# A change to a kernel

A Trainium2 kernel in raw Bass. Each change is traced through the code before it is run; then its result is given, and at the end why.

## The inputs

The reference program's inputs, by name, type and shape:

~~~text
x: float32 [1536, 512]
src: int32 [26112]
dst: int32 [26112]
edge_type_2: int32 [26112]
edge_weight: float32 [26112]
L0_gnn_img_feats: float32 [64, 36, 1024]
L0_gnn_Wf: float32 [512, 256]
L0_gnn_bf: float32 [256]
L0_gnn_Wi: float32 [1024, 256]
L0_gnn_bi: float32 [256]
L0_gnn_Wa: float32 [256, 1]
L0_gnn_ba: float32 [1]
L0_gnn_Wn: float32 [512, 512]
L0_gnn_bn: float32 [512]
L0_gnn_Wim: float32 [1024, 512]
L0_gnn_bim: float32 [512]
L0_gnn_Wap: float32 [1024, 512]
L0_gnn_bap: float32 [512]
L1_gnn_basis1: float32 [30, 512, 512]
L1_gnn_att1: float32 [2, 30]
L1_gnn_gate_w1: float32 [2, 512, 1]
L1_gnn_root1: float32 [512, 512]
L1_gnn_bias1: float32 [512]
L1_gnn_basis2: float32 [30, 512, 512]
L1_gnn_att2: float32 [2, 30]
L1_gnn_gate_w2: float32 [2, 512, 1]
L1_gnn_root2: float32 [512, 512]
L1_gnn_bias2: float32 [512]
L2_gnn_W1: float32 [512, 512]
L2_gnn_b1: float32 [512]
L2_gnn_Ws: float32 [4, 512, 512]
L2_gnn_bs: float32 [4, 512]
L2_gnn_eps: float32 [5]
L3_gnn_weight: float32 [512, 512]
L3_gnn_bias: float32 [512]
~~~

## The kernel

This version passes the check below. Parts that the changes do not touch are left out, as marked.

~~~python
import concourse.bass as bass
from concourse import mybir
from contextlib import ExitStack
F32, F16, BF16 = mybir.dt.float32, mybir.dt.float16, mybir.dt.bfloat16
I32 = mybir.dt.int32
ALU, ACT, AX = mybir.AluOpType, mybir.ActivationFunctionType, mybir.AxisListType
P = 128
N, D = 1536, 512
NT = N // P
E = 26112
ET = E // P
EC = ET + 4
ER = ET // 2
W = 16
NW = N // W
STEP = 3
MOST = -(-ET // STEP)
TW = W * 2 * NT
AWW = W * NT
REL = 4
RING = 3
CHUNKS_OF = {1: 8, 2: 8, 3: 4, 4: 4, 5: 4, 6: 4, 7: 4, 8: 0}
V_OF = {1: 0, 3: 1, 4: 2, 5: 3, 6: 4, 7: 5}
NORM_OF = {0: 0, 2: 1, 7: 2, 8: 3}
R_OF = {n: r for r, n in NORM_OF.items()}
BB_COUNT = {3: 3, 4: 4, 5: 4, 6: 5, 7: 5, 8: 6}
MEASURED = (0, 2, 4, 5, 6, 7)
N_SMALL = 5 + 4
LO_BY = 4096.0
RG, PJ = 36, 256
FAR = 1000.0
def tick(r, i):
    return NT * r + i + 1
def program(nc, ins, out):
    with ExitStack() as ctx:
        def sb(name, shape, dt):
            return ctx.enter_context(nc.sbuf_tensor(name, shape, dt))
        def sem(name):
            return ctx.enter_context(nc.semaphore(name))
        adj = sb("adj", [P, 3, NT, N], F16)
        hs = sb("hs", [P, 2, 2, NT, D], F16)
        xt = sb("xt", [P, NT, 4, P], F32)
        ident = sb("ident", [P, P], F32)
        ident16 = sb("ident16", [P, P], F16)
        psum = ctx.enter_context(nc.psum_tensor("psum", [P, 8, 512], F32))
        hflat = hs[:, :, :, :, :].rearrange("p a b c d -> p (a b c d)")
        wb = sb("wb", [P, 2, 4, D], F32)
# ... lines 48 to 66 left out
        def part(buf, byte, shape, dt=F32):
            n = 1
            for d in shape:
                n *= d
            v = buf[:, byte // 2:(byte + n * 4) // 2].bitcast(dt)
            if len(shape) == 1:
                return v
            names = "abcd"[:len(shape)]
            return v.rearrange(f"p ({' '.join(names)}) -> p {' '.join(names)}", **{k: n_ for k, n_ in zip(names, shape)})
        H1 = 2 * NT * D * 2
        wim = part(hflat, 0, [8, D])
# ... lines 78 to 85 left out
        wf = wb[:, 0, :, 0:PJ]
        adj_flat = [adj[:, m, :, :].rearrange("p j n -> p (j n)") for m in range(3)]
        logit_t = part(adj_flat[2], 0, [N])
        LOGIT = (2, 3, 7)
        tanh = part(adj_flat[2], 0, [2, 4, 512])
        LOTS = 3 * 9 * 2
# ... lines 92 to 98 left out
        def squares_of(r):
            v = ua[:, :, :] if r - 1 in NORM_OF else kits[kit_of[r - 1]]["yb"]
            return v.bitcast(BF16)[:, :, 0:D]
        sup = part(hflat, 0, [NT, D])
        aw = part(adj[:, 1:3, :, :].rearrange("p m j n -> p (m j n)"), 0, [NT, N])
        xs_dram = [nc.dram_tensor(f"x{k}_scratch", [N, D], F32, kind="Internal").ap() for k in range(3)]
        as_dram = nc.dram_tensor("as_scratch", [P, NT * N], F16, kind="Internal").ap()
        ts_dram = nc.dram_tensor("ts_scratch", [P, NT * N], F16, kind="Internal").ap()
        wc_dram = [nc.dram_tensor(f"comb{k}_scratch", [8, P, D], F32, kind="Internal").ap() for k in range(2)]
        aw_dram = nc.dram_tensor("aw_scratch", [P, NT, N], F32, kind="Internal").ap()
        flat = hs[:, :, :, :, :].rearrange("p a b c d -> p (a b c d)")
        at = 0
        def lay(n, dt, shape_str=None, **kw):
            nonlocal at
            size = n * (2 if dt in (F16, BF16) else 4) // 2
            v = flat[:, at:at + size]
            at += size
            if dt != F16:
                v = v.bitcast(dt)
            return v.rearrange(shape_str, **kw) if shape_str else v
        erow_i = lay(4 * 256, I32, "p (a e) -> p a e", a=4)
        erow = lay(4 * 256, F32, "p (a e) -> p a e", a=4)
        ecol = lay(4 * EC, F32, "p (a t) -> p a t", a=4)
        krel = lay(2 * 2 * EC, F32, "p (b a t) -> p b a t", b=2, a=2)
        iota_s = lay(REL * TW, F16)
        onehot_s = lay(STEP * P, F32, "p (k s) -> p k s", k=STEP)
        onehot_s16 = onehot_s.rearrange("p k s -> p (k s)").bitcast(BF16).rearrange("p (k s h) -> p k h s", k=STEP, h=2)[:, :, 1, :]
        onehot_t = lay(STEP * TW, F16, "p (k c) -> p k c", k=STEP)
        onehot_w = lay(STEP * AWW, F32, "p (k c) -> p k c", k=STEP)
        basis = [flat[:, 0:4 * D * 2].bitcast(F32), lay(4 * D, F32)]
        for m in (1, 2):
            basis.append(adj[:, m, NT - 3:NT, :].rearrange("p j n -> p (j n)")[:, 0:4 * D * 2].bitcast(F32))
        FAR_CHUNKS = 52
        def basis_of(n):
            return (n + 1) % 4 if n < FAR_CHUNKS else (n + 1) % 2
        def nth_of(n):
            return len([m for m in range(n + 1) if basis_of(m) == basis_of(n)])
        def follower(n):
            return min([m for m in range(n + 1, 64) if basis_of(m) == basis_of(n)], default=None)
        aw_stage = xt[:, :, :, :].rearrange("p a b d -> p (a b d)")[:, 0:2 * NT * P].rearrange("p (k j d) -> p k j d", k=2, j=NT)
        span = lay(2 * 2 * NW, F32, "p (f h w) -> p f h w", f=2, h=2)
        spant = lay(2 * NW, F32, "p (h w) -> p h w", h=2)
# ... lines 141 to 147 left out
        rest = xt[:, :, :, :].rearrange("p a b d -> p (a b d)")[:, 2 * NT * P:]
        aw_row = rest[:, 0:N]
        erow_d = rest[:, N:N + 256]
        spare = wb[:, :, :, :].rearrange("p a b n -> p (a b n)")[:, 2 * NT * P:2 * NT * P + 2 * D].rearrange("p (k n) -> p k n", k=2)
        mixed = [ua[:, 0, :], ua[:, 1, :], spare[:, 0, :], spare[:, 1, :]]
        typed = wb[:, :, :, :].rearrange("p a b n -> p (a b n)").bitcast(F16)[:, 0:2 * 2 * NT * P].rearrange("p (k m j d) -> p k m j d", k=2, m=2, j=NT)
        assert at <= 2 * 2 * NT * D
        c_ready = sem("c_ready")
        edges_in = sem("edges_in")
        side_ps, side_out = sem("side_ps"), sem("side_out")
        erow_ready = sem("erow_ready")
        ecol_ps = sem("ecol_ps")
        keys_ready = sem("keys_ready")
        span_ready = sem("span_ready")
        spant_ps = sem("spant_ps")
        wcol_ready = sem("wcol_ready")
        wrow_ps = sem("wrow_ps")
        ranges_ready = sem("ranges_ready")
        onehot_ready = [sem(f"onehot_ready{k}") for k in range(STEP)]
        onehot_free = [sem(f"onehot_free{k}") for k in range(STEP)]
        krel_ready = sem("krel_ready")
        win_free = [sem(f"win_free{b}") for b in range(RING)]
        typed_summed = sem("typed_summed")
        row_out = sem("row_out")
        dve_done = sem("dve_done")
        weights = {k: sem("in_" + k) for k in ("wf", "wi", "img", "wim", "small", "wn", "wt", "wbm", "ts_out", "ts_in", "root", "l1a", "l1b", "aw", "att", "as_out", "as_in")}
        gin_in = [sem(f"gin_in{k}") for k in range(6)]
        bias_in = {}
        x_in = [sem(f"x_in{k}") for k in range(NT // 3)]
        tiny = sem("tiny_ready")
        x_ps, x_cp, x_sq = sem("x_ps"), sem("x_cp"), sem("x_sq")
        proj_ps, proj_cp = sem("proj_ps"), sem("proj_cp")
        imgt_ps, imgt_cp, ip_ps, pb_ready = sem("imgt_ps"), sem("imgt_cp"), sem("ip_ps"), sem("pbias_ready")
        tanh_ready, tanh_used = sem("tanh_ready"), sem("tanh_used")
        lt_ready, ln_ps, logit_ready, exp_ready, att_ready, att_ps, att_cp = [sem(x) for x in (
            "logit_t_ready", "logit_ps", "logit_ready", "exp_ready", "att_ready", "att_ps", "att_t_ready")]
        gt_ps, gt_ready, g2_ps, g2_ready = sem("gt_ps"), sem("gt_ready"), sem("g2_ps"), sem("g2_ready")
        seen_ps, seen_read = sem("attended_ps"), sem("attended_read")
        sq_ready, sq_used, col_read = sem("sq_ready"), sem("sq_used"), sem("colnorms_read")
        r2_col, r2_all, scale_ready = sem("rownorm_col"), sem("rownorm_all"), sem("scale_ready")
        u_ps, u_hi, u_lo = sem("u_ps"), sem("u_hi"), sem("u_lo")
        h1_ready, h1t_ps, h1t_cp = sem("h1_ready"), sem("h1t_ps"), sem("h1t_cp")
        acc_ps, acc_read = sem("acc_ps"), sem("acc_read")
        m_ps, m_cp = sem("m_ps"), sem("m_cp")
# ... lines 192 to 196 left out
        y_ready, y_out = sem("y_ready"), [sem(f"y_out{k}") for k in range(2)]
        res_in = [sem(f"res_in{k}") for k in range(2)]
        gate_ps, gate_cp, gate_t = sem("gate_rows_ps"), sem("gate_rows_cp"), sem("gate_cols_ps")
        gate_sig, gate_ready = sem("gate_sig"), sem("gate_ready")
        norm_ready = sem("norm_ready")
        lsm_neg, lsm_exp = sem("lsm_negmax"), sem("lsm_lnsum")
        basis_in = [sem(f"basis_in{k}") for k in range(4)]
        comb_out = [sem(f"comb_out{k}") for k in range(4)]
        act_done = sem("act_done")
        attw_ready = sem("attw_ready")
        bb_in = [sem(f"bb_in{k}") for k in range(2)]
        fin = sem("fin")
        block = ctx.enter_context(nc.Block())
        BLOCKS = N // P
        PER = P // W
        CH = 2 * 32
        side, by_window = [], {u: [] for u in range(NW)}
        for u in range(NW):
            here = []
            s, q = u // PER - 1, u % PER
            if s >= 0 and 1 <= q <= 3:
                here += [("turn", s, 2 * (q - 1)), ("turn", s, 2 * (q - 1) + 1)]
            if u == NW - 1:
                here += [("turn", BLOCKS - 1, n) for n in range(6)]
            if u % 3 != 2:
                n = 2 * (u // 3) + u % 3
                here.append(("basis", n // (CH // 2), n % (CH // 2)))
            for what in here:
                by_window[u].append((len(side),) + what)
                side.append(what)
        lot_of = {what: n for n, what in enumerate(side)}
        def evicted(w):
            return win_free[w % RING], w // RING + 2
        def staged_again(s):
            return lot_of[("turn", s - 2, 5)] + 1
        def side_copied(n):
            return n + 3
        win = [psum[:, 2 * b:2 * b + 2, :] for b in range(RING)]
        bases = [ins[f"L1_gnn_basis{l + 1}"].rearrange("b (j i) o -> (b j) (i o)", j=4) for l in range(2)]
        combs = [wc_dram[l].rearrange("j (c q) o -> q j c o", q=4) for l in range(2)]
        FIRST_BITS, STEPS_BITS = ET.bit_length(), MOST.bit_length()
        PACKED = ((NW * MOST) << (FIRST_BITS + STEPS_BITS)) + (ET << STEPS_BITS) + MOST
        def unpack(v):
            why = "packed from values within these bounds"
            return (nc.s_assert_within((v >> STEPS_BITS) & ((1 << FIRST_BITS) - 1), 0, ET - 1, skip_runtime_bounds_check_because=why),
                    nc.s_assert_within(v & ((1 << STEPS_BITS) - 1), 1, MOST, skip_runtime_bounds_check_because=why),
                    nc.s_assert_within(v >> (FIRST_BITS + STEPS_BITS), 0, NW * MOST, skip_runtime_bounds_check_because=why))
        @block.sync
        def _(sp):
            for a, name in enumerate(("src", "dst", "edge_type_2")):
                sp.dma_start(erow_i[0:ER, a, :], ins[name].rearrange("(r e) -> r e", e=256)).then_inc(edges_in, 16)
            sp.dma_start(erow[0:ER, 3, :], ins["edge_weight"].rearrange("(r e) -> r e", e=256)).then_inc(edges_in, 16)
            def load_chunk(n):
                l, c = n // (CH // 2), n % (CH // 2)
                sp.dma_start(basis[basis_of(n)][0:120, :], bases[l][:, c * (4 * D):(c + 1) * (4 * D)]).then_inc(basis_in[basis_of(n)], 16)
            for n in range(3):
                load_chunk(n)
            sp.wait_ge(ecol_ps, 1)
            sp.wait_ge(span_ready, 4)
            load_chunk(3)
            for n in range(CH):
                l, c = n // (CH // 2), n % (CH // 2)
                lot = lot_of[("basis", l, c)]
                if follower(n):
                    sp.wait_ge(side_ps, lot + 1)
                    load_chunk(follower(n))
                sp.wait_ge(side_out, side_copied(lot))
                for q in range(4):
                    sp.dma_start(combs[l][q, :, c, :], mixed[n % 4][32 * q:32 * q + 8, :]).then_inc(comb_out[n % 4], 16)
            sp.wait_ge(side_ps, len(side) - 5)
            def x_tile(src, i):
                return src[P * i:P * i + P, :]
            x3 = ins["x"].rearrange("(g k p) d -> g p k d", p=P, k=3)
            for g in range(NT // 3):
                if g == 3:
                    sp.wait_ge(side_ps, len(side))
                    sp.wait_ge(typed_summed, BLOCKS)
                    sp.dma_start(wf, ins["L0_gnn_Wf"].rearrange("(k p) n -> p k n", p=P)).then_inc(weights["wf"], 16)
                    sp.wait_ge(x_ps, 3 * (g - 2))
                    sp.wait_ge(x_sq, 3 * (g - 2))
                sp.dma_start(x_first[:, 3 * (g % 3):3 * (g % 3) + 3, :], x3[g]).then_inc(x_in[g], 16)
            small = [
                (bcol[:, 0:2], ins["L0_gnn_bf"].rearrange("(k p) -> p k", p=P)),
                (bcol[:, 2:4], ins["L0_gnn_bi"].rearrange("(k p) -> p k", p=P)),
                (bcol[:, 4:5], ins["L0_gnn_ba"].unsqueeze(0).broadcast_to([P, 1])),
                (wa_pad[:, :, 31:32], ins["L0_gnn_Wa"].rearrange("(k p) o -> p k o", p=P)),
                (epsc[:, 0:5], ins["L2_gnn_eps"].unsqueeze(0).broadcast_to([P, 5])),
            ]
            for l in range(2):
                for t in range(2):
                    small.append((gw[:, l, :, t], ins[f"L1_gnn_gate_w{l + 1}"][t].rearrange("(k p) o -> p (k o)", p=P)))
            for to, of in small:
                sp.dma_start(to, of, allow_slow_non_contiguous=True).then_inc(weights["small"], 16)
            assert len(small) == N_SMALL
            sp.wait_ge(side_out, side_copied(len(side) - 1))
            sp.dma_start(ts_dram, adj_flat[2]).then_inc(weights["ts_out"], 16)
            sp.dma_start(as_dram, adj_flat[0]).then_inc(weights["as_out"], 16)
            def bias(slot, k, of):
                sp.dma_start(kits[k]["bb"][:, slot, :], of.unsqueeze(0).broadcast_to([P, D])).then_inc(bb_in[slot], 16)
            sp.wait_ge(weights["ts_out"], 16)
            bias(0, 0, ins["L0_gnn_bn"])
            bias(1, 0, ins["L0_gnn_bim"])
            wap = ins["L0_gnn_Wap"].rearrange("(h k p) n -> h p k n", h=2, p=P)
            sp.wait_ge(proj_ps, 6)
            sp.dma_start(wb[:, 0, :, :], wap[0]).then_inc(weights["wt"], 16)
            sp.wait_ge(u_ps, tick(0, NT - 1))
            sp.dma_start(wb[:, 1, :, :], wap[1]).then_inc(weights["wbm"], 16)
            sp.wait_ge(h1_ready, NT)
            bias(0, 0, ins["L0_gnn_bap"])
            def norm_tiles(n, k, src, dst, early=None):
                for i in range(NT + 2):
                    if i == 2 and early:
                        early()
                    if i < NT:
                        if i >= 2:
                            sp.wait_ge(var_ready, tick(n, i - 2))
                        sp.dma_start(kits[k]["xin"][:, i % 2, :], x_tile(src, i)).then_inc(res_in[i % 2], 16)
                    if i >= 2:
                        sp.wait_ge(y_ready, tick(n, i - 2))
                        sp.dma_start(x_tile(dst, i - 2), kits[k]["yb"][:, i % 2, :]).then_inc(y_out[i % 2], 16)
            def relations(l):
                for t in range(2):
                    sp.dma_start(wb[:, t, :, :], wc_dram[l][4 * t:4 * t + 4].rearrange("j p o -> p j o")).then_inc(weights["l1" + "ab"[l]], 16)
            def roots(l):
                sp.dma_start(root, ins[f"L1_gnn_root{l + 1}"].rearrange("(k p) n -> p k n", p=P)).then_inc(weights["root"], 16)
            def first_of_l1():
                for k in range(4):
                    sp.wait_ge(comb_out[k], 64 * 17)
                sp.wait_ge(o_ps, tick(0, NT - 1))
                sp.wait_ge(acc_ps, tick(0, NT - 1))
                sp.wait_ge(g2_ps, 1)
                sp.wait_ge(weights["as_out"], 16)
                relations(0)
                roots(0)
                sp.wait_ge(o_read, tick(0, NT - 1))
                for l in range(2):
                    bias(l, 1, ins[f"L1_gnn_bias{l + 1}"])
            def gin_weights(l):
                r = 3 + l
                w_in = ins["L2_gnn_W1"] if l == 0 else ins["L2_gnn_Ws"][l - 1]
                sp.dma_start(wb[:, r % 2, :, :], w_in.rearrange("(k p) n -> p k n", p=P)).then_inc(gin_in[l], 16)
            def gin_bias(l):
                bias((3 + l) % 2, 2, ins["L2_gnn_b1"] if l == 0 else ins["L2_gnn_bs"][l - 1])
            norm_tiles(0, 0, ins["x"], xs_dram[0], early=first_of_l1)
            for k in range(2):
# ... lines 342 to 374 left out
        def _(pool):
            pool.memset(ident[:], 0.0).then_inc(c_ready, 1)
            pool.wait_ge(c_ready, 1)
            pool.affine_select(out=ident[:], in_=ident[:], compare_op=ALU.not_equal, fill=1.0, base=0,
                               pattern=[[-1, P]], channel_multiplier=1).then_inc(c_ready, 1)
            pool.wait_ge(c_ready, 2)
# ... lines 381 to 389 left out
            pool.memset(zeros, 0.0)
            pool.tensor_copy(ident16[:], ident[:])
            pool.memset(ones[:], 1.0)
            pool.memset(gw[:], 0.0)
# ... lines 394 to 401 left out
            pool.sem_inc(row_out, 16)
            pool.sem_inc(side_out, 2)
            pool.wait_ge(keys_ready, 1)
            for a in range(2):
# ... lines 406 to 418 left out
        def _(dve):
            n_dve = [0]
            def step(ins_):
                n_dve[0] += 1
                ins_.then_inc(dve_done, 1)
                dve.wait_ge(dve_done, n_dve[0])
# ... lines 425 to 469 left out
            dve.wait_ge(weights["att"], 16 * 16)
            step(dve.tensor_reduce(attm[0:120, :], ident[0:120, 0:120].rearrange("p (b j) -> p j b", j=4), AX.X, ALU.add))
            for l in range(2):
                for t in range(2):
# ... lines 474 to 487 left out
            def window(w):
                return dve.value_load(wrow_i[0:1, 0, w:w + 1], min_val=0, max_val=PACKED)
            def sum_types(s):
                for k in range(RING):
                    dve.wait_ge(*evicted(PER * s + PER - 1 - k))
                dve.tensor_tensor(adj[:, 0, :, P * s:P * s + P], typed[:, s % 2, 0, :, :], typed[:, s % 2, 1, :, :], ALU.add).then_inc(typed_summed, 1)
            dve.wait_ge(c_ready, 7)
            following = window(0)
# ... lines 496 to 513 left out
            def x_turned(tiles):
                for i in tiles:
                    if i == 6:
                        dve.wait_ge(row_out, 16 * (NT + 1))
                    dve.wait_ge(x_ps, i + 1)
                    dve.tensor_copy(xt[:, i, :, :].rearrange("p k n -> p (k n)"), psum[:, 6 + i % 2, :]).then_inc(x_cp, 1)
# ... lines 520 to 533 left out
            seen = [0]
            def column_max(bank, n_slots):
                seen[0] += 4 * n_slots
                dve.wait_ge(sq_used, seen[0])
                dve.tensor_reduce(scl[:, 3:4], psum[:, bank:bank + n_slots, :].rearrange("p b c -> p (b c)"), AX.X, ALU.max).then_inc(col_read, 1)
            def next_column_max(i, r):
                if i == 10 and r < 8:
                    column_max(2, 2 if r in (1, 2) else 1)
            def scale(bound2=None, bias_ap=None):
# ... lines 543 to 545 left out
                if bound2 is None:
                    n_r2[0] += 1
                    dve.wait_ge(r2_all, n_r2[0])
                    step(dve.tensor_scalar(scl[:, 6:7], scl[:, 3:4], scl[:, 5:6], 4.0, ALU.mult, ALU.mult))
                else:
                    step(dve.tensor_scalar(scl[:, 6:7], scl[:, 3:4], float(bound2), None, ALU.mult))
                if bias_ap is not None:
# ... lines 553 to 565 left out
            def norm_end(n, i, k, st, y):
                kit = kits[k]
                dve.wait_ge(std_ready, tick(n, i))
                step(dve.reciprocal(st[:, 9:10], st[:, 8:9]))
                if tick(n, i) > 2:
                    t = NT * n + i
                    dve.wait_ge(y_out[i % 2], 16 * (t // 2))
                if n < 3 and i >= 2:
                    dve.wait_ge(t_ps, tick(R_OF[n], i - 2))
                dve.tensor_scalar(kit["yb"][:, i % 2, :], y, st[:, 6:7], st[:, 9:10], ALU.subtract, ALU.mult).then_inc(y_ready, 1)
                dve.wait_ge(y_ready, tick(n, i))
# ... lines 577 to 650 left out
            def layernorm(n, i, k, y):
                st = lnst[:, i % 2, :]
                step(dve.bn_stats(st[:, 0:6], y))
                dve.bn_aggr(st[:, 6:8], st[:, 0:6]).then_inc(var_ready, 1)
                norm_end(n, i, k, st, y)
            kit = kits[1]
            for l in range(2):
                r = 1 + l
                scale(520.0 if l == 0 else None)
                dve.wait_ge(gate_sig, l + 1)
                dve.tensor_scalar(gates[:, 1, :, :], gates[:, 0, :, :], scl[:, 0:1], None, ALU.mult).then_inc(gate_ready, 1)
                dve.wait_ge(gate_ready, l + 1)
                for i in range(NT):
# ... lines 664 to 667 left out
                    x.then_inc(u_lo, 1)
                dve.wait_ge(bb_in[l], 16 * (3 if l == 0 else 2))
                for i in range(NT):
                    dve.wait_ge(o_ps, tick(r, i))
# ... lines 672 to 674 left out
                    if l == 0:
# ... lines 676 to 680 left out
                        next_column_max(i, r + 1)
                    else:
                        dve.scalar_tensor_tensor(vt[:, :], psum[:, i % 2, :], scl[:, 1:2], vt[:, :], ALU.mult, ALU.add).then_inc(acc_read, 1)
                        dve.wait_ge(acc_read, tick(r, i))
# ... lines 685 to 692 left out
            def log_softmax_end(i):
                v, st = kit["yb"][:, i % 2, :], lnst[:, i % 2, :]
                dve.wait_ge(lsm_exp, i + 1)
                step(dve.tensor_tensor(sml[:, i % 2, 3:4], sml[:, i % 2, 0:1], sml[:, i % 2, 2:3], ALU.subtract))
                dve.wait_ge(res_in[i % 2], 16 * ((2 * NT + i) // 2 + 1))
                dve.wait_ge(y_out[i % 2], 16 * ((2 * NT + i) // 2))
                if i >= 2:
                    dve.wait_ge(t_ps, tick(7, i - 2))
                step(dve.scalar_tensor_tensor(v, ua[:, i % 2, :], sml[:, i % 2, 3:4], kit["xin"][:, i % 2, :], ALU.add, ALU.add))
                step(dve.bn_stats(st[:, 0:6], v))
                dve.bn_aggr(st[:, 6:8], st[:, 0:6]).then_inc(var_ready, 1)
            def normed(i):
                v, st = kit["yb"][:, i % 2, :], lnst[:, i % 2, :]
                dve.wait_ge(std_ready, tick(2, i))
                step(dve.reciprocal(st[:, 9:10], st[:, 8:9]))
                dve.tensor_scalar(v, v, st[:, 6:7], st[:, 9:10], ALU.subtract, ALU.mult).then_inc(y_ready, 1)
            for l in range(5):
                r = 3 + l
                scale(520.0 if l == 0 else None)
                for i in range(NT):
                    dve.wait_ge(u_hi, tick(r, i))
# ... lines 714 to 746 left out
                dve.tensor_tensor(vt[:, :], psum[:, i % 2, :], kit["bb"][:, 0, :], ALU.add).then_inc(acc_read, 1)
                dve.wait_ge(acc_read, tick(8, i))
                t = 3 * NT + i
                dve.wait_ge(res_in[i % 2], 16 * (t // 2 + 1))
                step(dve.tensor_tensor(vt[:, :], vt[:, :], kit["xin"][:, i % 2, :], ALU.add))
                layernorm(3, i, 2, vt[:, :])
        @block.scalar
        def _(act):
            for l in range(2):
                for t in range(2):
                    for j in range(4):
                        act.dma_start(attc[j:120:4, l, t:t + 1], ins[f"L1_gnn_att{l + 1}"][t].unsqueeze(1),
                                      allow_slow_non_contiguous=True).then_inc(weights["att"], 16)
            act.wait_ge(ranges_ready, 1)
            def side_lot(n, kind, a, q):
                bank = psum[:, 6 + n % 2, :]
                act.wait_ge(side_ps, n + 1)
                if kind == "basis":
                    n = a * (CH // 2) + q
                    act.wait_ge(comb_out[n % 4], 64 * (n // 4 + 1))
                    act.activation(mixed[n % 4], bank, ACT.Copy).then_inc(side_out, 1)
                elif q == 1:
                    for t in range(2):
                        x = act.activation(adj[:, 1 + t, a, (1 - t) * 1024:(1 - t) * 1024 + 512],
                                           bank.bitcast(F16)[:, t * 512:t * 512 + 512], ACT.Copy)
                    x.then_inc(side_out, 1)
                elif q < 3:
                    act.activation(adj[:, 1 + q // 2, a, q // 2 * 512:q // 2 * 512 + 1024],
                                   bank.bitcast(F16), ACT.Copy).then_inc(side_out, 1)
                else:
                    if q == 3:
                        act.wait_ge(row_out, 16 * (a + 1))
                    act.activation(aw_row[:, 512 * (q - 3):512 * (q - 2)], bank, ACT.Copy).then_inc(side_out, 1)
                    if q == 5:
                        act.wait_ge(side_out, side_copied(n))
                        act.dma_start(aw_dram[:, a, :], aw_row).then_inc(row_out, 16)
            def move_keys(n):
                act.wait_ge(krel_ready, n)
                for a, by in ((0, REL * TW), (1, REL * AWW)):
                    x = act.activation(krel[:, n % 2, a, :], krel[:, (n - 1) % 2, a, :], ACT.Copy, bias=float(-by))
                x.then_inc(krel_ready, 1)
            following = act.value_load(wrow_i[0:1, 2, 0:1], min_val=1, max_val=NW * MOST)
            for w in range(NW):
                s, u, b = w // PER, w % PER, w % RING
                through = following
                if w + 1 < NW:
                    following = act.value_load(wrow_i[0:1, 2, w + 1:w + 2], min_val=1, max_val=NW * MOST)
                if u == 0 and s >= 2:
                    act.wait_ge(side_ps, staged_again(s))
                    act.wait_ge(typed_summed, s - 1)
                act.wait_ge(onehot_free[STEP - 1], through + 1)
                act.activation(typed[:, s % 2, :, :, W * u:W * u + W],
                               win[b][:, 0, 0:TW].rearrange("p (d m j) -> p m j d", d=W, m=2), ACT.Copy)
                act.activation(aw_stage[:, s % 2, :, W * u:W * u + W],
                               win[b][:, 1, 0:AWW].rearrange("p (d j) -> p j d", d=W), ACT.Copy).then_inc(win_free[b], 1)
                if w % REL == REL - 1 and w // REL + 2 < NW // REL:
                    move_keys(w // REL + 2)
                for lot in by_window[w]:
                    side_lot(*lot)
            n_act = [0]
            def step(ins_):
                n_act[0] += 1
                ins_.then_inc(act_done, 1)
                act.wait_ge(act_done, n_act[0])
            for k in range(4):
                act.wait_ge(comb_out[k], 64 * 17)
            for i in range(NT):
                act.wait_ge(x_in[i // 3], 16)
                if i == 3:
                    act.dma_start(img[0:RG, :], ins["L0_gnn_img_feats"][0]).then_inc(weights["img"], 16)
                    act.dma_start(wi, ins["L0_gnn_Wi"].rearrange("(k p) n -> p k n", p=P)).then_inc(weights["wi"], 16)
                if i == 9:
                    act.dma_start(wb[:, 1, :, :], ins["L0_gnn_Wn"].rearrange("(k p) n -> p k n", p=P)).then_inc(weights["wn"], 16)
                    act.dma_start(wim, ins["L0_gnn_Wim"].rearrange("(k p) n -> p k n", p=P)).then_inc(weights["wim"], 16)
                if i >= 2:
                    act.wait_ge(x_sq, i - 1)
                act.activation(ua[:, i % 2, :], x_first[:, i % 9, :], ACT.Square, accum_out=norm2[:, i:i + 1]).then_inc(x_sq, 1)
            seen = [0]
            def colnorms(slot, chunks, squares):
                for c in chunks:
                    seen[0] += 1
                    if seen[0] > 2:
                        act.wait_ge(sq_used, seen[0] - 2)
                    act.activation(squares[:, c % 2, :], wb[:, slot + c // 4, c % 4, :], ACT.Square).then_inc(sq_ready, 1)
            def next_colnorms(r, i):
                c = 2 * (i - 5)
                if 0 <= c < CHUNKS_OF[r]:
                    if c == 0:
                        act.wait_ge(weights["l1" + "ab"[r - 1]] if r < 3 else gin_in[r - 3], 32 if r < 3 else 16)
                    colnorms(0 if r < 3 else r % 2, (c, c + 1), squares_of(r))
            act.wait_ge(weights["wn"], 16)
            act.wait_ge(x_sq, NT)
# ... lines 839 to 851 left out
            for i in range(NT + 1):
# ... lines 853 to 861 left out
                act.wait_ge(t_ps, tick(0, j))
                act.activation(xt[:, j, :, :].rearrange("p k n -> p (k n)"), psum[:, 7, :], ACT.Copy).then_inc(t_cp, 1)
                next_colnorms(1, j)
            def transposed(r, i):
                act.wait_ge(t_ps, tick(r, i))
                act.activation(xt[:, i, :, :].rearrange("p k n -> p (k n)"), psum[:, 7, :], ACT.Copy).then_inc(t_cp, 1)
                next_colnorms(r + 1, i)
            def std(n, i):
                act.wait_ge(var_ready, tick(n, i))
                act.activation(lnst[:, i % 2, 8:9], lnst[:, i % 2, 7:8], ACT.Sqrt, bias=bcol[:, 5:6]).then_inc(std_ready, 1)
            def relu(r, i):
                if r == 1:
                    act.wait_ge(acc_read, tick(r, i))
                else:
                    act.wait_ge(v_pre, tick(V_OF[r] - 1, i))
                act.activation(ua[:, i % 2, :], ua[:, i % 2, :], ACT.Relu).then_inc(relu_ready, 1)
                act.wait_ge(relu_ready, tick(V_OF[r], i))
                act.activation(kits[kit_of[r]]["mt"][:, i % 2, :, :].rearrange("p k n -> p (k n)"), ua[:, i % 2, :], ACT.Square,
                               accum_out=norm2[:, i:i + 1]).then_inc(v_ready, 1)
            for l in range(2):
                r = 1 + l
                act.wait_ge(gate_ps, l + 1)
                act.activation(vt[0:96, :], psum[0:96, 6, :], ACT.Copy).then_inc(gate_cp, 1)
                act.wait_ge(gate_t, l + 1)
                if l:
# ... lines 887 to 890 left out
                for i in range(NT):
                    act.wait_ge(u_ps, tick(r, i))
                    for t in range(2):
                        x = act.activation(hs[:, t, 0, i, :], psum[:, 2 + 2 * (i % 2) + t, :], ACT.Copy, scale=gates[:, 1, i, t:t + 1])
                    x.then_inc(u_hi, 1)
                for i in range(NT + 1):
                    if l == 0:
                        if i < NT:
                            relu(r, i)
                    elif i < NT:
                        std(1, i)
                    if i:
                        transposed(r, i - 1)
            for l in range(5):
                r = 3 + l
                act.wait_ge(scale_ready, 4 + l)
                for i in range(NT):
                    act.wait_ge(u_ps, tick(r, i))
                    act.activation(hs[:, 0, 0, i, :], psum[:, 2 + i % 2, :], ACT.Copy, scale=scl[:, 0:1]).then_inc(u_hi, 1)
                for i in range(NT + 1):
                    if i < NT:
                        if l < 4:
                            relu(r, i)
                        else:
                            act.wait_ge(lsm_neg, i + 1)
                            step(act.activation(kits[2]["mt"][:, i % 2, :, :].rearrange("p k n -> p (k n)"), ua[:, i % 2, :], ACT.Exp,
# ... lines 917 to 929 left out
            for i in range(NT):
                act.wait_ge(u_ps, tick(8, i))
                act.activation(sup[:, i, :], psum[:, 2 + i % 2, :], ACT.Copy).then_inc(u_hi, 1)
            for i in range(NT):
                std(3, i)
        @block.tensor
        def _(pe):
# ... lines 937 to 939 left out
            for a in range(4):
                for h in range(2):
                    c = 256 * (a % 2) + ER * h
                    x = pe.transpose(psum[:, a // 2, c:c + ER], erow[0:ER, a, P * h:P * h + P], ident[0:ER, 0:ER])
            x.then_inc(ecol_ps, 1)
            pe.wait_ge(span_ready, 4)
            for f in range(2):
                for h in range(2):
                    x = pe.transpose(psum[0:NW, 2 + f, ER * h:ER * h + ER], span[0:ER, f, h, :], ident[0:ER, 0:ER])
            x.then_inc(spant_ps, 1)
            pe.wait_ge(wcol_ready, 1)
            for f in range(2):
                x = pe.matmul(psum[0:1, 4, NW * f:NW * f + NW], wcol[0:NW, 2 + f:3 + f], ident[0:NW, 0:NW], start=True, stop=True)
            x.then_inc(wrow_ps, 1)
            pe.wait_ge(ranges_ready, 1)
            pe.wait_ge(attw_ready, 2)
            pe.wait_ge(c_ready, 8)
            def side_lot(n, kind, a, q):
                bank = psum[:, 6 + n % 2, :]
                pe.wait_ge(side_out, side_copied(n - 2))
                if kind == "basis":
                    c = a * (CH // 2) + q
                    pe.wait_ge(basis_in[basis_of(c)], 16 * nth_of(c))
                    for v in range(4):
                        x = pe.matmul(bank[32 * v:32 * v + 32, :], attw[0:120, a, :], basis[basis_of(c)][0:120, D * v:D * v + D], start=True, stop=True)
                else:
                    if q == 0:
                        for k in range(RING):
                            pe.wait_ge(*evicted(PER * a + PER - 1 - k))
                    if q < 3:
                        for m in range(8):
                            t, j = divmod(8 * q + m, NT)
                            x = pe.transpose(bank.bitcast(F16)[:, P * m:P * m + P], typed[:, a % 2, t, j, :], ident16[:])
                    else:
                        for m in range(4):
                            x = pe.transpose(bank[:, P * m:P * m + P], aw_stage[:, a % 2, 4 * (q - 3) + m, :], ident[:])
                x.then_inc(side_ps, 1)
            def window(w):
                return pe.value_load(wrow_i[0:1, 0, w:w + 1], min_val=0, max_val=PACKED)
            following = window(0)
            for w in range(NW):
                b = w % RING
                _, steps, before = unpack(following)
                if w + 1 < NW:
                    following = window(w + 1)
                pe.wait_ge(win_free[b], w // RING + 1)
                for c in range(2):
                    pe.matmul(win[b][:, c, 0:2], zeros, zeros[:, 0:2], start=True, stop=True, skip_group_check=True)
                with pe.Fori(0, steps) as q:
                    for k in range(STEP):
                        pe.wait_ge(onehot_ready[k], before + q + 1)
                        pe.matmul(win[b][:, 0, 0:TW], onehot_s16[:, k, :], onehot_t[:, k, :], start=False, stop=True, skip_group_check=True)
                        x = pe.matmul(win[b][:, 1, 0:AWW], onehot_s[:, k, :], onehot_w[:, k, :], start=False, stop=True, skip_group_check=True)
                        x.then_inc(onehot_free[k], 1)
                for lot in by_window[w]:
                    side_lot(*lot)
            pe.wait_ge(side_out, side_copied(len(side) - 1))
            def x_turned(tiles):
                for i in tiles:
                    pe.wait_ge(x_in[i // 3], 16)
                    if i >= 2:
                        pe.wait_ge(x_cp, i - 1)
                    for k in range(4):
                        x = pe.transpose(psum[:, 6 + i % 2, P * k:P * k + P], x_first[:, i % 9, P * k:P * k + P], ident[:])
                    x.then_inc(x_ps, 1)
            x_turned(range(9))
            pe.wait_ge(weights["img"], 16)
            for k in range(8):
                x = pe.transpose(psum[:, 4, RG * k:RG * k + RG], img[0:RG, P * k:P * k + P], ident[0:RG, 0:RG])
            x.then_inc(imgt_ps, 1)
            pe.wait_ge(imgt_cp, 1)
# ... lines 1011 to 1025 left out
            seen = [0]
            def colnorms(bank, chunks, squares):
                for c in chunks:
                    seen[0] += 1
                    pe.wait_ge(sq_ready, seen[0])
                    pe.matmul(psum[:, bank + c // 4, :], ones[:], squares[:, c % 2, :], start=c % 4 == 0, stop=c % 4 == 3).then_inc(sq_used, 1)
            def rows(bank, i, w, first=True, last=True):
                for k in range(4):
                    x = pe.matmul(psum[:, bank, :], xt[:, i, k, :], w[:, k, :], start=first and k == 0, stop=last and k == 3)
                return x
            def aggregate(r, i, mats, between=None):
                n = 0
                for t, m in enumerate(mats):
                    for j in range(NT):
# ... lines 1040 to 1042 left out
                        for half in range(2):
                            n += 1
                            own = r in range(3, 8)
                            x = pe.matmul(psum[:, i % 2 + (4 * half if own else 0), :], adj[:, m, j, P * i:P * i + P], hs[:, t, half, j, :],
                                          start=n == 1 or (own and n == 2), stop=n == 2 * NT * len(mats) or (own and n == 2 * NT - 1))
                        if n == 2 * NT * len(mats):
                            x.then_inc(acc_ps, 1)
                        if between and j % 3 == 2:
                            between(1)
            def back(i):
                for k in range(4):
                    x = pe.transpose(psum[:, 7, P * k:P * k + P], src_t(i)[:, P * k:P * k + P], ident[:])
                return x
            def next_colnorms(r, i):
                c = 2 * (i - 6)
                if 0 <= c < CHUNKS_OF[r]:
                    colnorms(2, (c, c + 1), squares_of(r))
            def all_gates(l):
                pe.wait_ge(t_cp, tick(l, NT - 1))
                for k in range(4):
                    for c in range(3):
                        x = pe.matmul(psum[32 * c:32 * c + 32, 6, :], gw[:, l, k, :], xt[:, 4 * c:4 * c + 4, k, :], start=k == 0, stop=k == 3)
                x.then_inc(gate_ps, 1)
                pe.wait_ge(gate_cp, l + 1)
                for q in range(4):
                    x = pe.transpose(psum[:, 7, 96 * q:96 * q + 96], vt[0:96, P * q:P * q + P], ident[0:96, 0:96])
                x.then_inc(gate_t, 1)
            def u_tile(r, i):
# ... lines 1071 to 1076 left out
                if r in (1, 2):
# ... lines 1078 to 1083 left out
                    rows(b + 1, i, wb[:, 1, :, :]).then_inc(u_ps, 1)
                else:
                    if i == 0:
                        pe.wait_ge(gin_in[r - 3], 16)
                    if i >= 2:
                        pe.wait_ge(u_lo if r < 8 else u_hi, tick(r, i - 2))
                    rows(2 + i % 2, i, wb[:, r % 2, :, :]).then_inc(u_ps, 1)
            n_dots = [0]
            def dots(count):
                for _ in range(count):
                    n = n_dots[0]
                    if n == LOTS:
                        return
                    n_dots[0] += 1
                    c, a, h = n // 18, n // 2 % 9, n % 2
                    pe.wait_ge(tanh_ready, n + 1)
                    for g in range(4):
                        x = pe.matmul(psum[32 * g:32 * g + 32, LOGIT[c], :], wa_pad[:, h, 31 - a:63 - a], tanh[:, n % 2, g, :],
                                      start=a == 0 and h == 0, stop=a == 8 and h == 1)
                    x.then_inc(tanh_used, 1)
# ... lines 1104 to 1111 left out
            for i in range(NT + 1):
# ... lines 1113 to 1117 left out
                if i > 0:
# ... lines 1119 to 1121 left out
                    for k in range(4):
                        x = pe.transpose(psum[:, 6, P * k:P * k + P], ua[:, (i - 1) % 2, P * k:P * k + P], ident[:])
                    x.then_inc(h1t_ps, 1)
            pe.wait_ge(weights["wt"], 16)
# ... lines 1126 to 1131 left out
            for i in range(NT + 1):
# ... lines 1133 to 1136 left out
                if i:
# ... lines 1138 to 1141 left out
                    for k in range(4):
                        x = pe.transpose(psum[:, 6, P * k:P * k + P], ua[:, j % 2, P * k:P * k + P], ident[:])
                    x.then_inc(m_ps, 1)
                    dots(1)
# ... lines 1146 to 1154 left out
            for i in range(NT):
                x = pe.transpose(psum[:, 2 + i // 4, P * (i % 4):P * (i % 4) + P], logit_t[:, P * i:P * i + P], ident[:])
            x.then_inc(ln_ps, 1)
            pe.wait_ge(att_ready, 1)
            for q in range(3):
                for k in range(4):
                    x = pe.transpose(psum[0:RG, 4 + q, P * k:P * k + P], att[:, 4 * q + k, :], ident[:])
                x.then_inc(att_ps, 1)
            def attended(j):
                pe.wait_ge(att_cp, j // 4 + 1)
                if j >= 2:
                    pe.wait_ge(seen_read, j - 1)
                pe.matmul(psum[:, j % 2, :], att_t[0:RG, P * j:P * j + P], g2[0:RG, :], start=True, stop=True).then_inc(seen_ps, 1)
            attended(0)
            attended(1)
            for j in range(NT):
# ... lines 1171 to 1178 left out
                for k in range(4):
                    x = pe.transpose(psum[:, 7, P * k:P * k + P], kits[0]["yb"][:, j % 2, P * k:P * k + P], ident[:])
                x.then_inc(t_ps, 1)
                next_colnorms(1, j)
            def finish(r, i, src, ready):
                if i == NT - 1:
                    u_tile(r + 1, 0)
                    if r >= 2:
                        u_tile(r + 1, 1)
                pe.wait_ge(ready, tick(V_OF[r] if ready is relu_ready else NORM_OF[r], i))
                if i:
                    pe.wait_ge(t_cp, tick(r, i - 1))
                for k in range(4):
                    x = pe.transpose(psum[:, 7, P * k:P * k + P], src[:, i % 2, P * k:P * k + P], ident[:])
                x.then_inc(t_ps, 1)
                next_colnorms(r + 1, i)
# ... lines 1195 to 1237 left out
def kernel(**inputs):
# ... lines 1239 to 1243 left out
    for name, a in inputs.items():
        a = np.ascontiguousarray(a)
        arrays[f"in_{name}"] = a
        aps[name] = nc.dram_tensor(f"in_{name}", a.shape, mybir.dt.from_np(a.dtype), kind="ExternalInput").ap()
    out = nc.dram_tensor("out", [N, D], F32, kind="ExternalOutput").ap()
# ... lines 1249 to 1252 left out
~~~

## The check

Each version is built for the chip and then run in the instruction-level simulator with its race detector on. The run must end, and the outputs must be finite and agree with the reference within bounds. A version can fail by a data race, a semaphore race, a deadlock, NaN or inf, wrong values, a read of memory that it has not written, or a refusal by the build. The simulator fills memory that was never written with NaN and refuses most reads of bytes that still belong to an earlier tile. The race detector takes semaphore waits and drains, with what follows from them, as order. Queue order serves between TensorE's matmuls and transposes, except in the row-tile case below; on another engine it does not order a compute instruction's write after an earlier compute instruction's read, whatever the distance. It also counts as data races, when nothing orders them, two engines on one PSUM bank and 32-partition quadrant, reads included; two matmuls from different row tiles of one tiling mode into one bank and quadrant; and two Pool instructions in which different Q7 cores both read or both write the same 16 partitions, the cores being counted from each operand's start partition. A wait on an engine's compute instruction covers its earlier compute instructions. Most reads of SBUF or PSUM bytes last written under another tensor's name are refused, padding included.

## Change 1, to the kernel above

~~~diff
--- before.py
+++ after.py
@@ -167,7 +167,7 @@
         onehot_free = [sem(f"onehot_free{k}") for k in range(STEP)]
         krel_ready = sem("krel_ready")
         win_free = [sem(f"win_free{b}") for b in range(RING)]
-        typed_summed = sem("typed_summed")
+        typed_summed, typed_turned = sem("typed_summed"), [sem(f"typed_turned{k}") for k in range(2)]
         row_out = sem("row_out")
         dve_done = sem("dve_done")
         weights = {k: sem("in_" + k) for k in ("wf", "wi", "img", "wim", "small", "wn", "wt", "wbm", "ts_out", "ts_in", "root", "l1a", "l1b", "aw", "att", "as_out", "as_in")}
@@ -215,9 +215,9 @@
             here = []
             s, q = u // PER - 1, u % PER
             if s >= 0 and 1 <= q <= 3:
-                here += [("turn", s, 2 * (q - 1)), ("turn", s, 2 * (q - 1) + 1)]
+                here += [("turn", s, q - 1)]
             if u == NW - 1:
-                here += [("turn", BLOCKS - 1, n) for n in range(6)]
+                here += [("turn", BLOCKS - 1, n) for n in range(3)]
             if u % 3 != 2:
                 n = 2 * (u // 3) + u % 3
                 here.append(("basis", n // (CH // 2), n % (CH // 2)))
@@ -228,7 +228,7 @@
         def evicted(w):
             return win_free[w % RING], w // RING + 2
         def staged_again(s):
-            return lot_of[("turn", s - 2, 5)] + 1
+            return lot_of[("turn", s - 2, 2)] + 1
         def side_copied(n):
             return n + 3
         win = [psum[:, 2 * b:2 * b + 2, :] for b in range(RING)]
@@ -263,7 +263,7 @@
                 sp.wait_ge(side_out, side_copied(lot))
                 for q in range(4):
                     sp.dma_start(combs[l][q, :, c, :], mixed[n % 4][32 * q:32 * q + 8, :]).then_inc(comb_out[n % 4], 16)
-            sp.wait_ge(side_ps, len(side) - 5)
+            sp.wait_ge(side_ps, len(side) - 2)
             def x_tile(src, i):
                 return src[P * i:P * i + P, :]
             x3 = ins["x"].rearrange("(g k p) d -> g p k d", p=P, k=3)
@@ -289,6 +289,8 @@
                 sp.dma_start(to, of, allow_slow_non_contiguous=True).then_inc(weights["small"], 16)
             assert len(small) == N_SMALL
             sp.wait_ge(side_out, side_copied(len(side) - 1))
+            for k in range(2):
+                sp.wait_ge(typed_turned[k], 16 * BLOCKS)
             sp.dma_start(ts_dram, adj_flat[2]).then_inc(weights["ts_out"], 16)
             sp.dma_start(as_dram, adj_flat[0]).then_inc(weights["as_out"], 16)
             def bias(slot, k, of):
@@ -765,21 +767,18 @@
                     n = a * (CH // 2) + q
                     act.wait_ge(comb_out[n % 4], 64 * (n // 4 + 1))
                     act.activation(mixed[n % 4], bank, ACT.Copy).then_inc(side_out, 1)
-                elif q == 1:
-                    for t in range(2):
-                        x = act.activation(adj[:, 1 + t, a, (1 - t) * 1024:(1 - t) * 1024 + 512],
-                                           bank.bitcast(F16)[:, t * 512:t * 512 + 512], ACT.Copy)
-                    x.then_inc(side_out, 1)
-                elif q < 3:
-                    act.activation(adj[:, 1 + q // 2, a, q // 2 * 512:q // 2 * 512 + 1024],
-                                   bank.bitcast(F16), ACT.Copy).then_inc(side_out, 1)
                 else:
-                    if q == 3:
+                    if q == 0:
                         act.wait_ge(row_out, 16 * (a + 1))
-                    act.activation(aw_row[:, 512 * (q - 3):512 * (q - 2)], bank, ACT.Copy).then_inc(side_out, 1)
-                    if q == 5:
+                    act.activation(aw_row[:, 512 * q:512 * (q + 1)], bank, ACT.Copy).then_inc(side_out, 1)
+                    if q == 2:
                         act.wait_ge(side_out, side_copied(n))
                         act.dma_start(aw_dram[:, a, :], aw_row).then_inc(row_out, 16)
+            def turn_types(s):
+                act.wait_ge(*evicted(PER * s + PER - 1))
+                for t in range(2):
+                    act.dma_start_transpose(adj[:, 1 + t, s, :].rearrange("p (j n) -> p j n", j=NT),
+                                            typed[:, s % 2, t, :, :].rearrange("p j n -> p (j n)")).then_inc(typed_turned[s % 2], 16)
             def move_keys(n):
                 act.wait_ge(krel_ready, n)
                 for a, by in ((0, REL * TW), (1, REL * AWW)):
@@ -793,6 +792,7 @@
                     following = act.value_load(wrow_i[0:1, 2, w + 1:w + 2], min_val=1, max_val=NW * MOST)
                 if u == 0 and s >= 2:
                     act.wait_ge(side_ps, staged_again(s))
+                    act.wait_ge(typed_turned[s % 2], 32 * (s // 2))
                     act.wait_ge(typed_summed, s - 1)
                 act.wait_ge(onehot_free[STEP - 1], through + 1)
                 act.activation(typed[:, s % 2, :, :, W * u:W * u + W],
@@ -801,6 +801,8 @@
                                win[b][:, 1, 0:AWW].rearrange("p (d j) -> p j d", d=W), ACT.Copy).then_inc(win_free[b], 1)
                 if w % REL == REL - 1 and w // REL + 2 < NW // REL:
                     move_keys(w // REL + 2)
+                if u == PER - 1:
+                    turn_types(s)
                 for lot in by_window[w]:
                     side_lot(*lot)
             n_act = [0]
@@ -966,13 +968,8 @@
                     if q == 0:
                         for k in range(RING):
                             pe.wait_ge(*evicted(PER * a + PER - 1 - k))
-                    if q < 3:
-                        for m in range(8):
-                            t, j = divmod(8 * q + m, NT)
-                            x = pe.transpose(bank.bitcast(F16)[:, P * m:P * m + P], typed[:, a % 2, t, j, :], ident16[:])
-                    else:
-                        for m in range(4):
-                            x = pe.transpose(bank[:, P * m:P * m + P], aw_stage[:, a % 2, 4 * (q - 3) + m, :], ident[:])
+                    for m in range(4):
+                        x = pe.transpose(bank[:, P * m:P * m + P], aw_stage[:, a % 2, 4 * q + m, :], ident[:])
                 x.then_inc(side_ps, 1)
             def window(w):
                 return pe.value_load(wrow_i[0:1, 0, w:w + 1], min_val=0, max_val=PACKED)
~~~

### Trace

1. The hunks, in order.
   - `typed_turned` is a new pair of semaphores, one per half of `typed`.
   - The `turn` lots per block drop from six to three, in `side` and for the last block.
   - `staged_again` looks up `("turn", s - 2, 2)` instead of lot 5.
   - The sync engine's wait before the x loads becomes `len(side) - 2`.
   - The sync engine waits `typed_turned[k] >= 16 * BLOCKS` before the `ts_dram` store.
   - On the scalar engine the copies from banks 6/7 into `adj[:, 1:3]` go. The three remaining lots fill `aw_row`. `turn_types(s)` issues two transposing DMAs from `typed` to `adj[:, 1 + t, s, :]`.
   - The scalar engine waits `typed_turned[s % 2] >= 32 * (s // 2)` before it refills a half.
   - `turn_types` is called at `u == PER - 1`.
   - The tensor engine keeps only the `aw_stage` transposes.

2. Do the lot counts still agree? BLOCKS = 12, PER = 8, NW = 96. Block s has lots q = 0, 1, 2 at windows 8(s+1)+1 to +3, and block 11 has all three at window 95. Window 95 has 95 % 3 = 2, so no basis lot follows it. `side` thus ends with turn(11, 0..2), and `len(side) - 2` is met by the first of them, as `len(side) - 5` was with six. That lot holds `evicted(...)` for the three ring slots. Consistent.

3. Do the aw rows still arrive? Trip q = 0 waits `row_out >= 16 * (a + 1)`; the Pool engine's `pool.sem_inc(row_out, 16)` gives the first 16. Slices 0:512, 512:1024 and 1024:1536 fill `aw_row`. At q = 2, `side_copied(n)` = n + 3 equals the 2 initial increments plus n + 1 copies. The tensor engine reads `aw_stage[..., 4 * q + m, :]`, j = 0..11. The order and values close.

4. Is the new transpose the right shape and legal? Source `typed[:, s % 2, t, :, :]` is [128, 1536] F16 and the destination is [128, 12, 128] F16 in SBUF. The Trainium skill's DMA page asks for a 2-byte dtype, an SBUF destination, a partition count that is a multiple of 16, and an SP or ACT issuer; all hold. Row starts are multiples of 3072 bytes within `adj` and `wb`, so 32-byte alignment depends only on the base addresses. Block j of the result must be the transpose of typed block j. The removed code sent t = 0, j = 0..7 to columns 0:1024, j = 8..11 to 1024:1536, and t = 1 likewise into `adj[:, 2]`, so the placement agrees. All printed transposes are issued from the scalar engine, so a second transposing stream does not arise here.

5. Is the source complete when the transpose is issued? `act.wait_ge(*evicted(PER * s + PER - 1))`: for s = 0, w = 7, slot 1, value 7 // 3 + 2 = 4. Slot 1 gets one initial increment and those of w = 1, 4, 7, which makes 4. For s = 11, w = 95, slot 2, value 33: 1 + 32. The increment rides on the later activation of the window, and a wait on it covers the scalar engine's earlier copies. Closed by that wait.

6. Does the early write hit the basis chunks lying in `adj[:, m, NT - 3:NT, :]`? Block 9 is written after window 79. Chunks n < 52 may use those buffers; n = 49 (window 73) and n = 50 (window 75) are the last in buffers 2 and 3. Before window 79 the scalar engine ran the side lot of window 78, whose `act.wait_ge(side_ps, n + 1)` covers those matmuls. `follower(49)` and `follower(50)` are None, so no later load goes there. Closed.

7. Is a half of `typed` refilled while a transpose still reads it? At s = 2 the wait is `typed_turned[0] >= 32`: two DMAs of 16. At s = 6 it is 96, which is blocks 0, 2, 4. At s = 10 it is 160, blocks 0, 2, 4, 6, 8. At s = 11 it is 32 * 5 = 160 on the odd semaphore, blocks 1 to 9. Only full totals are awaited, so partial engine completions cannot meet a wait early. Blocks 10 and 11 are covered by none of these waits; the totals of 192 appear only in the sync engine's new loop.

8. What next writes the bytes of `typed` after blocks 10 and 11? `typed` is `wb` flattened as F16, elements 0:6144, that is floats 0 to 3071: half 0 is floats 0:1536 and half 1 is 1536:3072. `wf = wb[:, 0, :, 0:PJ]` is floats 0:256, 512:768, 1024:1280 and 1536:1792. It overlaps half 0 (block 10) and half 1 (block 11).

9. Which waits precede that write? On the sync engine, at g == 3:
   `sp.wait_ge(side_ps, len(side))`, `sp.wait_ge(typed_summed, BLOCKS)`, then `sp.dma_start(wf, ...)`.
   Formerly `side_ps` counted the tensor engine's transposes of `typed`, so the full count meant every read was over. Now `side_ps` counts only basis matmuls and `aw_stage` transposes. `typed_summed` covers the vector engine's reads. Neither counts the transposing DMAs, and the wait on `typed_turned` stands after the x loop and the small loads, later in the same stream.

10. Does some other chain cover the DMA reads? The tensor engine's last lots wait `side_out`, which the scalar engine raises after issuing `turn_types(11)`; that orders issue only. The skill's DMA page states that two DMAs are ordered only through the completion semaphore, and block 11's transposes complete on `typed_turned[1]` only, block 10's on `typed_turned[0]`. No instruction before the `wf` load waits for 192 on either. Hence the `wf` write and the reads of `typed` by block 11's transposes are unordered, at floats 1536:1792.

11. A second place of the same kind: the scalar engine at i == 9 issues `act.dma_start(wb[:, 1, :, :], ins["L0_gnn_Wn"]...)`, floats 2048:4096, over half 1. Its waits before that are `comb_out`, `x_in` and `x_sq`, none of which include `typed_turned`. Sharing the issuing engine with the transposes orders nothing.

12. Are readers of the new `adj` contents ordered? The `ts_dram` store waits for 192 on both semaphores: 6 blocks x 2 DMAs x 16. That total is reachable, so no hang there. Readers in `aggregate` rest on partly omitted lines; nothing is decided on them.

13. Weighing. The counts and shapes close, and the waits can all be met. The first fault met is the load of `wf` into `wb` while the last block's transposing DMAs of `typed` have no completion wait before it; the `Wn` load follows with the same gap. The gap in order exists on every schedule, whatever the timing. A build refusal over the transposing DMA is the lesser alternative, with nothing printed to support it. The forecast is a data race.

Verdict before the run: it fails with a data race (chance of passing: 6 in 100).

### Result

The version failed with a data race.

~~~text
RaceCondition: Single-core race (core 0)
WRITE(wb) without proper synchronization with prior op READ(wb) that updates typed_turned1 to 176, but this WRITE only waited on typed_turned1 >= 160. Both are SDMA packets (numbered per (queue, engine) ring, over the whole run, in the order their producers registered them): prior is packets on HWDGE queue of Activation (qActDynamicHW) engines 0,1,2,3,4,5,6,7,8,9,10,11,12,13,14,15 (#49 on engine 0); current is packets on HWDGE queue of SP (qSPDynamicHW) engines 0,1,2,3,4,5,6,7,8,9,10,11,12,13,14,15 (#327 on engine 0): different DMA queues, and nothing but a waited semaphore orders packets acro [cut]
Prior Instruction I-16246 : ACT DmaTransposeAnt wait:S[win_free2]>=33 out=[dt.float16@adj_set+35328:[[55296, 128], [128, 12], [1, 128]]] in=[dt.float16@wb_set+3072:[[8192, 128], [1, 1536]]] tile_src_rows=16 tile_src_cols=128  update:S[typed_turned1]+=16
Current Instruction I-508 :  SP DMACopy wait:S[typed_summed]>=12 out=[dt.float32@wb_set:[[4096, 128], [512, 4], [1, 256]]] in=[dt.float32@in_L0_gnn_Wf_set:[[256, 128], [32768, 4], [1, 256]]] queue=qSPDynamicHW mode=Copy oob_is_err=True cce_op=AluOpType.bypass single_packet=False ant_dge_precooked=True  update:S[in_wf]+=16
~~~

## Trying a fix

Step 9 found it: I-508, the `wf` load, follows `typed_turned1 >= 160` at best, while I-16246, a block 11 transpose reading `typed` half 1, raises it to 176; its pair makes 192. The wait must precede g == 3's loads, since `x_in[3]` then also orders step 11's `Wn` load.

~~~diff
--- before.py
+++ after.py
@@ -272,4 +272,6 @@
                     sp.wait_ge(side_ps, len(side))
                     sp.wait_ge(typed_summed, BLOCKS)
+                    for k in range(2):
+                        sp.wait_ge(typed_turned[k], 16 * BLOCKS)
                     sp.dma_start(wf, ins["L0_gnn_Wf"].rearrange("(k p) n -> p k n", p=P)).then_inc(weights["wf"], 16)
                     sp.wait_ge(x_ps, 3 * (g - 2))
@@ -290,6 +292,4 @@
             assert len(small) == N_SMALL
             sp.wait_ge(side_out, side_copied(len(side) - 1))
-            for k in range(2):
-                sp.wait_ge(typed_turned[k], 16 * BLOCKS)
             sp.dma_start(ts_dram, adj_flat[2]).then_inc(weights["ts_out"], 16)
             sp.dma_start(as_dram, adj_flat[0]).then_inc(weights["as_out"], 16)
~~~

Both halves reach 6 x 32 = 192 before `wf` is loaded. The scalar engine waits `x_in[3]` at i == 9 before the `Wn` load, and that x load is issued after the new waits. The `ts_dram` store stays covered by program order on the sync engine. All transposes are issued without needing group 3, so no deadlock arises. The remaining risk is a hidden fault in left-out lines, or wrong values from the transpose layout. Chance of passing: 80 in 100.

The patched version passed the check.

The pass confirms that full totals of 192 ahead of the `wf` load order it after every transpose, for build and simulator; the patched version was not run on a chip. It cures the fault. It gives up any overlap of the last transposes with the `wf` load and the sync engine's later loads. The `Wn` load needs no wait of its own while `x_in[3]` is issued after these waits.

## Why change 1 failed

The deciding rule, from the Trainium skill's DMA page, is that a DMA which depends on another has to be issued after a wait on that one's completion semaphore. Here the two DMAs are on different queues, so queue order does not serve between them, and no wait before the `wf` load covers block 11's transposes. Before the change, `sp.wait_ge(side_ps, len(side))` protected these lines, because the tensor engine's transposes of `typed` were counted there. A chip is exposed too: the load can replace bytes a transpose has yet to read, giving wrong adjacency values (not run).

The trace in hindsight. Steps 8 and 9 and, for block 11, the conclusion of step 10 hold and decide the case. Two remarks in step 10 are too wide. Of the tensor engine's last lots only the very last waits for a copy made after `turn_types(11)`. A completion semaphore is also not the only order between DMAs: within one ring, that is one queue of one DMA engine, a later packet's write comes after an earlier packet's read.

Step 11's second fault, the `Wn` load over floats 2048:4096, is absent from the patched version. The message reports only the `wf` load, so no run shows the `Wn` fault. Step 11's remark that sharing the issuing engine "orders nothing" is too strong: the `Wn` load and the transposes share the scalar engine's queue, and within one ring the load's writes come after the transposes' reads. That does not cover the load as a whole, because the packets may be spread over several DMA engines and nothing is ordered across them.

The initial `win_free` increment in step 5 is on left-out lines; the first `pe.wait_ge(win_free[b], w // RING + 1)` implies it. The patched version settles, for build and simulator, the doubts of steps 4 and 12 on operand legality, placement and the readers of `adj`.

To carry over. When reads of a buffer move from a compute engine to DMAs with their own semaphore, find every later write to those bytes, aliases included, and check that each is ordered after those reads; a wait for the full count of the DMAs that read those bytes gives that order.
